# A change to a kernel

A Trainium2 kernel in raw Bass. Each change is traced through the code before it is run; then its result is given, and at the end why.

## The inputs

From the reference program:

~~~python
kernel_name = 'mk_xattn_ffn_d1_seqx_r2_69ca5d'
~~~

The reference program's inputs, by name, type and shape:

~~~text
x: float32 [1, 4096, 512]
ctx_768: float32 [1, 3202, 384]
mask_BxS_bf1: bool [1, 4096]
mask_BxS2_bf1: bool [1, 3202]
L0_xattn_Wq: float32 [512, 128]
L0_xattn_Wk: float32 [384, 128]
L0_xattn_Wv: float32 [384, 512]
L0_xattn_W_film_in: float32 [512, 1024]
L0_xattn_b_film_in: float32 [1024]
L0_xattn_W_film_out: float32 [512, 1024]
L0_xattn_b_film_out: float32 [1024]
L0_xattn_g_norm_in: float32 [512]
L0_xattn_b_norm_in: float32 [512]
L0_xattn_g_norm_out: float32 [512]
L0_xattn_b_norm_out: float32 [512]
L0_xattn_g_ffn: float32 [512]
L0_xattn_b_ffn: float32 [512]
L0_xattn_W1: float32 [512, 2048]
L0_xattn_b1: float32 [2048]
L0_xattn_W2: float32 [2048, 512]
L0_xattn_b2: float32 [512]
L0_xattn_log_dt: float32 [512]
L0_xattn_A_re: float32 [512, 64]
L0_xattn_A_im: float32 [512, 64]
L0_xattn_C_re: float32 [512, 64]
L0_xattn_C_im: float32 [512, 64]
L0_xattn_D_skip: float32 [512]
L0_xattn_mod_gate: float32 []
L0_ffn_w1: float32 [2048, 512]
L0_ffn_conv_w: float32 [2048, 1, 3]
L0_ffn_conv_b: float32 [2048]
L0_ffn_w2: float32 [512, 2048]
~~~

## The kernel

This version passes the check below. Parts that the changes do not touch are left out, as marked.

~~~python
import math
from contextlib import ExitStack
import numpy as np
import concourse.bass as bass
from concourse import mybir
F32 = mybir.dt.float32
BF16 = mybir.dt.bfloat16
F32R = mybir.dt.float32r
I32 = mybir.dt.int32
U8 = mybir.dt.uint8
ALU = mybir.AluOpType
ACT = mybir.ActivationFunctionType
AX = mybir.AxisListType
P = 128
T, D = 4096, 512
G, DV = 3202, 384
H, DH = 4, 32
# ... lines 18 to 21 left out
TILES = T // P
# ... lines 23 to 28 left out
SCALE = 1.0 / math.sqrt(DH)
SEGS = 22
SEG = -(-G // SEGS)
CAND = SEGS * 8
# ... lines 33 to 35 left out
BANK = 512
SCORE_CHUNKS = -(-G // BANK)
# ... lines 38 to 40 left out
    def sb(name, shape, dt=F32):
        return scope.enter_context(nc.sbuf_tensor(name, shape, dt))
# ... lines 43 to 45 left out
I8 = mybir.dt.int8
# ... lines 47 to 53 left out
def prepare(nc, sem, const, a, KT, mean, dram):
    scope, sb, ps = phase_scope(nc)
# ... lines 56 to 65 left out
    with scope:
# ... lines 67 to 115 left out
        with nc.Block() as block:
# ... lines 117 to 193 left out
            def _(pool):
# ... lines 195 to 199 left out
                def load_piece(m, k):
                    into = next_w[:, k] if m == 0 else next_w[:, k].rearrange("p (e d) -> p e d", e=4)
                    pool.dma_start(into, w1_p[k, :, :] if m == 0 else w2_p[k, :, :, :]).then_inc(s[f"next_in{k}"], 16)
# ... lines 203 to 415 left out
            def _(act):
                def std(q):
                    act.wait_ge(s["std_wanted"], q + 1)
                    nc.scalar.activation(rstd[:], mv[:, :, 1], ACT.Sqrt, bias=eps[:, 0:1]).then_inc(s["std_ready"], 1)
# ... lines 420 to 431 left out
                def copy_turned(q):
                    if q:
                        act.wait_ge(s["q_done"], q)
                    for c in range(DC):
                        act.wait_ge(s["x_turned"], DC * q + c + 1)
                        nc.scalar.activation(xtT[:, c, :], tp[:, c, :], ACT.Copy).then_inc(s["xtT_ready"], 1)
                def copy_product(q):
                    if q in FILMS:
                        if q:
                            act.wait_ge(s["film_stored"], 16 * (q // 2))
                        for c in range(VC):
                            u = bank_use(q, c)
                            act.wait_ge(s["mp_done"], u + 1)
                            nc.scalar.activation(film[:, c, :], mp[u % 2][:], ACT.Copy, scale=gate[:, 0:1]).then_inc(s["mp_read"], 1)
# ... lines 446 to 451 left out
                def sizes_of(m):
                    for k in range(PIECES):
                        act.wait_ge(s[f"next_in{k}"], 16 * (m + 1))
                        act.drain()
                        nc.scalar.activation(junk[:], next_w[:, k], ACT.Abs, accum_out=sizes[:, m, k:k + 1]).then_inc(s["sized"], 1)
# ... lines 457 to 460 left out
                def scale(m):
                    act.wait_ge(s["inverse_ready"], m + 1)
                    for k in range(PIECES):
                        nc.scalar.activation(next_w[:, k], next_w[:, k], ACT.Identity, scale=inverse[:, m:m + 1], bias=plus_round[:, 0:1]).then_inc(s["scaled"], 1)
                def finish(m):
                    for k in range(PIECES):
# ... lines 467 to 470 left out
                        nc.scalar.activation(rounded[:, i % 2], next_w[:, k], ACT.Identity, bias=minus_round[:, 0:1]).then_inc(s["rounded"], 1)
# ... lines 472 to 517 left out
                copy_turned(7)
# ... lines 519 to 521 left out
            def _(pe):
# ... lines 523 to 549 left out
                def product(q):
                    pe.wait_ge(s[f"ring_in{q % 2}"], 16 * (q // 2 + 1))
                    if q in FILMS:
                        for c in range(VC):
                            into = bank(bank_use(q, c))
                            for k in range(DC):
                                last = nc.tensor.matmul(into[:], lhsT=wvT[:, k, c * P:(c + 1) * P], rhs=ring[:, q % 2, k, :],
                                                        start=(k == 0), stop=(k == DC - 1))
                            last.then_inc(s["mp_done"], 1)
                    else:
                        into = bank(bank_use(q))
                        for k in range(DC):
                            last = nc.tensor.matmul(into[0:1, :], lhsT=offset[:, k:k + 1], rhs=ring[:, q % 2, k, :], start=(k == 0), stop=(k == DC - 1))
                        last.then_inc(s["mp_done"], 1)
                def total_size(m):
                    pe.wait_ge(s["sized"], PIECES * (m + 1))
                    into = bank(total_use(m))
                    for k in range(PIECES):
                        last = nc.tensor.matmul(into[:, 0:1], lhsT=every[:], rhs=sizes[:, m, k:k + 1], start=(k == 0), stop=(k == PIECES - 1))
# ... lines 569 to 581 left out
                    turn_x(q)
                    if q in TOTALS:
                        total_size(TOTALS.index(q))
                    product(q)
                    queries(q)
def attention(nc, sem, const, a, KT, dram):
    scope, sb, ps = phase_scope(nc)
    ident, ones = const["ident"], const["ones"]
    with scope:
        ctx = sb("ctx", [P, GC, DV])
        hidden = sb("hidden", [P, G], I8)
        S = sb("S", [P, 2, H, G])
        E = sb("E", [P, 2, G])
        attnT = sb("attnT", [P, 2, 4, P])
        q = sb("q", [P, 2, 2, H // 2, P], F32R)
        cand = sb("cand", [P, H, CAND])
        tops = sb("tops", [P, 2, H, TOP])
        tied = sb("tied", [P, H])
        below = sb("below", [P, H])
        count = sb("count", [P, H])
        expected = sb("expected", [P, H])
        zeros = sb("zeros", [P, H])
        sign_of_zero = sb("sign_of_zero", [P, H])
        flags = sb("flags", [1, H + 1])
        masked = sb("masked", [1, 1], I32)
        mrow = sb("mrow", [1, 1])
        tmask8 = sb("tmask8", [P, TILES], U8)
        tmask = sb("tmask", [P, TILES])
        nmax = sb("nmax", [P, H])
        etop = sb("etop", [P, H, TOP], BF16)
        den = sb("den", [P, H])
        lden = sb("lden", [P, H])
# ... lines 614 to 619 stand in the diff
        mask8 = E[:, 0, :].bitcast(U8)[:, 0:G]
        signs = E[:, 0, :].bitcast(BF16)[:, 0:G]
        s = {n: sem("attn_" + n) for n in (
            "ctx_in", "mask_in", "tmask_ready", "zeros_set", "zero_signed", "expected_set", "q_in0", "q_in1", "score_done", "score_copied", "below_ready", "counted",
            "flags_done", "flags_copied", "tops_final", "lden_ready", "ebias_ready", "e_ready", "e_used", "summed01", "summed02", "summed", "last_summed", "turned",
            "turn_copied", "times_done", "u_copied", "u_stored", "passed")}
        PAIRS_OF_HEADS = (slice(1, 3), slice(0, 4, 3))
        EARLY, LATE = (1, 2), (3, 0)
        GROUPS = 2 * SCORE_CHUNKS
        TURNS = SCORE_CHUNKS
        UNROLL = 4
        FIRST = 3
        STEADY = TILES - 4
        def live(n):
            return not isinstance(n, int) or 0 <= n < TILES
        def chunk(j):
            return slice(j * BANK, min((j + 1) * BANK, G))
        def pair_of(h):
            return 0 if h in EARLY else 1
        def bank(p, j):
            return (p * SCORE_CHUNKS + j) % 2
        with nc.Block() as block:
            @block.sync
            def _(sp):
# ... lines 644 to 653 left out
                sp.wait_ge(s["mask_in"], 32)
                sp.dma_start(ctx[:, 0:GC - 1, :], a["ctx"][0:(GC - 1) * P, :].rearrange("(k p) c -> p k c", p=P)).then_inc(s["ctx_in"], 16)
                sp.dma_start(ctx[0:GLAST, GC - 1, :], a["ctx"][(GC - 1) * P:G, :]).then_inc(s["ctx_in"], 16)
                with sp.Fori(0, TILES // 2 - 1) as i:
                    for b in range(2):
                        sp.wait_ge(s["score_done"], GROUPS * (2 * i + b + 1))
                        load_queries(2 * i + b + 2, b)
            @block.gpsimd
            def _(pool):
                nc.gpsimd.memset(zeros[:], 0.0).then_inc(s["zeros_set"], 1)
                nc.gpsimd.memset(expected[:], float(G - 2 * TOP + 1))
                pool.drain()
                pool.wait_ge(s["zero_signed"], 1)
                nc.gpsimd.tensor_tensor(expected[:], expected[:], sign_of_zero[:], ALU.subtract).then_inc(s["expected_set"], 1)
                def turn(n, b, last=False):
                    pool.wait_ge(s["lden_ready"], n + 1)
                    nc.gpsimd.tensor_tensor(ebias[:, b, :], nmax[:], lden[:], ALU.subtract).then_inc(s["ebias_ready"], 1)
                    pool.wait_ge(s["e_used"], H * n + 4)
                    for j in range(SCORE_CHUNKS):
                        nc.gpsimd.tensor_tensor(S[:, b, 0, chunk(j)], S[:, b, 0, chunk(j)], S[:, b, 1, chunk(j)],
                                                ALU.add).then_inc(s["summed01"], 1)
                    if last:
                        return
                    pool.drain()
                    pool.wait_ge(s["e_used"], H * n + 6)
                    for j in range(SCORE_CHUNKS):
                        nc.gpsimd.tensor_tensor(S[:, b, 0, chunk(j)], S[:, b, 0, chunk(j)], S[:, b, 2, chunk(j)],
                                                ALU.add).then_inc(s["summed02"], 1)
                    pool.drain()
                    for j in range(SCORE_CHUNKS):
                        nc.gpsimd.tensor_tensor(S[:, b, 0, chunk(j)], S[:, b, 0, chunk(j)], S[:, b, 3, chunk(j)],
                                                ALU.add).then_inc(s["summed"], 1)
                with pool.Fori(0, TILES // 2 - 1) as i:
                    for b in range(2):
                        turn(2 * i + b, b)
                turn(TILES - 2, 0)
                turn(TILES - 1, 1, last=True)
            @block.vector
            def _(dve):
# ... lines 693 to 702 left out
                def segments(n, b, h):
                    dve.wait_ge(s["score_copied"], GROUPS * n + SCORE_CHUNKS * (pair_of(h) + 1) + 2)
                    dve.sem_inc(s["passed"], 1)
                    with dve.If(any_masked > 0):
                        nc.vector.scalar_tensor_tensor(S[:, b, h, :], hidden[:], MASKED, S[:, b, h, :], ALU.mult, ALU.add)
                        dve.drain()
                    for k in range(SEGS):
                        nc.vector.max(cand[:, h, 8 * k:8 * k + 8], S[:, b, h, k * SEG:min((k + 1) * SEG, G)])
                def keep_top(n, b, h):
                    dve.wait_ge(s["e_ready"], H * n + h + 1)
                    nc.vector.scalar_tensor_tensor(S[:, b, h, :], S[:, b, h, :], tops[:, b, h, TOP - 1:TOP], E[:, h % 2, :],
                                                   ALU.is_ge, ALU.mult).then_inc(s["e_used"], 1)
                def exact(b, h):
                    src, rest = S[:, b, h, :], E[:, 0, :]
# ... lines 717 to 723 left out
                    nc.vector.tensor_tensor(rest, rest, S[:, b, h, :], ALU.is_equal)
                    dve.drain()
                    nc.vector.scalar_tensor_tensor(S[:, b, h, :], rest, LOWEST, S[:, b, h, :], ALU.mult, ALU.add)
                    dve.drain()
                def thresholds(b, heads):
                    dve.drain()
                    for r in range(TOP // 8):
                        for h in heads:
                            nc.vector.max(tops[:, b, h, 8 * r:8 * r + 8], cand[:, h, :])
                        dve.drain()
                        if r < TOP // 8 - 1:
                            for h in heads:
                                nc.vector.match_replace(cand[:, h, :], tops[:, b, h, 8 * r:8 * r + 8], cand[:, h, :], LOWEST)
                            dve.drain()
                    for h in heads:
                        nc.vector.tensor_scalar(tied[:, h:h + 1], tops[:, b, h, TOP - 2:TOP - 1], tops[:, b, h, TOP - 1:TOP], 2.0 ** -100, ALU.subtract, ALU.is_lt)
                    dve.drain()
                    for h in heads:
                        last = nc.vector.tensor_scalar(below[:, h:h + 1], tied[:, h:h + 1], BEYOND, tops[:, b, h, TOP - 1:TOP], ALU.mult, ALU.subtract)
                    last.then_inc(s["below_ready"], 1)
                def check(n, b):
                    dve.wait_ge(s["flags_copied"], n + 1)
                    dve.sem_inc(s["passed"], 1)
                    some = dve.value_load(flags[0:1, H:H + 1].bitcast(I32), min_val=0, max_val=2 ** 31 - 1)
                    with dve.If(some > 0):
                        for h in range(H):
                            this = dve.value_load(flags[0:1, h:h + 1].bitcast(I32), min_val=0, max_val=2 ** 31 - 1)
                            with dve.If(this > 0):
                                exact(b, h)
                    dve.sem_inc(s["tops_final"], 1)
                def turn(n, b, first=False):
                    segments(n, b, 1)
                    segments(n, b, 2)
                    if not first:
                        check(n - 1, 1 - b)
                    thresholds(b, EARLY)
                    if not first:
                        keep_top(n - 1, 1 - b, 0)
                        keep_top(n - 1, 1 - b, 1)
                        keep_top(n - 1, 1 - b, 2)
                        keep_top(n - 1, 1 - b, 3)
                    segments(n, b, 3)
                    segments(n, b, 0)
                    thresholds(b, LATE)
                dve.sem_inc(s["e_used"], 2)
                turn(0, 0, first=True)
                for n in range(1, FIRST):
                    turn(n, n % 2)
# ... lines 772 to 779 stand in the diff
                for j in range(SCORE_CHUNKS):
                    nc.vector.tensor_tensor(S[:, 1, 2, chunk(j)], S[:, 1, 2, chunk(j)], S[:, 1, 3, chunk(j)], ALU.add)
                dve.drain()
                dve.wait_ge(s["summed01"], SCORE_CHUNKS * TILES)
                for j in range(SCORE_CHUNKS):
                    nc.vector.tensor_tensor(S[:, 1, 0, chunk(j)], S[:, 1, 0, chunk(j)], S[:, 1, 2, chunk(j)], ALU.add).then_inc(s["last_summed"], 1)
            @block.scalar
            def _(act):
                act.sem_inc(s["score_copied"], 2)
                act.sem_inc(s["turn_copied"], 2)
                act.sem_inc(s["u_stored"], 16)
                act.sem_inc(s["u_copied"], 1)
                def copy_scores(n, b, p, j):
                    act.wait_ge(s["score_done"], GROUPS * n + SCORE_CHUNKS * p + j + 1)
                    w = chunk(j).stop - chunk(j).start
                    nc.scalar.activation(S[:, b, PAIRS_OF_HEADS[p], chunk(j)], score[bank(p, j)][:, :, 0:w], ACT.Copy).then_inc(s["score_copied"], 1)
                def count_kept(n, b, h):
                    act.drain()
# ... lines 798 to 803 stand in the diff
                    nc.scalar.activation(flags[0:1, 0:H], fp[0:1, 0:H], ACT.Copy, accum_out=flags[0:1, H:H + 1]).then_inc(s["flags_copied"], 1)
                def sums_of_exps(n, b):
                    act.wait_ge(s["tops_final"], n + 1)
                    nc.scalar.mul(nmax[:], tops[:, b, :, 0], -SCALE)
                    act.drain()
                    for h in range(H):
                        nc.scalar.activation(etop[:, h, :], tops[:, b, h, :], ACT.Exp, bias=nmax[:, h:h + 1], scale=SCALE,
                                             accum_out=den[:, h:h + 1])
                    act.drain()
                    nc.scalar.activation(lden[:], den[:], ACT.Ln, scale=float(H)).then_inc(s["lden_ready"], 1)
                def probabilities(n, b, h):
                    if h == 0:
                        act.wait_ge(s["ebias_ready"], n + 1)
                    act.wait_ge(s["e_used"], H * n + h + 1)
                    nc.scalar.activation(E[:, h % 2, :], S[:, b, h, :], ACT.Exp, bias=ebias[:, b, h:h + 1],
                                         scale=SCALE).then_inc(s["e_ready"], 1)
                def copy_turned(n, b, g):
                    act.wait_ge(s["turned"], TURNS * n + g + 1)
                    act.wait_ge(s["times_done"], TURNS * n + g + 1)
                    w = min(4, GC - 4 * g)
                    e = (TURNS * b + g) % 2
                    if g < TURNS - 1:
                        nc.scalar.activation(attnT[:, e], tp[e][:], ACT.Copy).then_inc(s["turn_copied"], 1)
                    else:
                        nc.scalar.activation(attnT[:, e, 0:w - 1, :], tp[e][:, 0:w - 1, :], ACT.Copy)
                        nc.scalar.activation(attnT[0:GLAST, e, w - 1, :], tp[e][0:GLAST, w - 1, :], ACT.Copy).then_inc(s["turn_copied"], 1)
                def copy_context(n):
                    act.wait_ge(s["times_done"], TURNS * (n + 1) + 2)
                    act.sem_inc(s["passed"], 1)
                    act.wait_ge(s["u_stored"], 16 * (n + 1))
                    act.sem_inc(s["passed"], 1)
                    nc.scalar.activation(u[:], up[:, 0:DV], ACT.Copy, scale=tmask[:, bass.ds(n, 1)]).then_inc(s["u_copied"], 1)
                    act.wait_ge(s["u_copied"], n + 2)
                    act.sem_inc(s["passed"], 1)
                    act.dma_start(dram["u"][bass.ts(n, P), :], u[:]).then_inc(s["u_stored"], 16)
                act.wait_ge(s["zeros_set"], 1)
                nc.scalar.activation(sign_of_zero[:], zeros[:], ACT.Sign, bias=zeros[:, 0:1]).then_inc(s["zero_signed"], 1)
                nc.scalar.preload_act_table_set("natural_log_exp_and_others")
                def turn(n, b):
                    if live(n - 1):
                        count_kept(n - 1, 1 - b, 0)
                    if live(n - 3):
                        copy_context(n - 3)
                    if live(n - 2):
                        copy_turned(n - 2, b, 0)
                    if live(n - 1):
                        copy_flags(n - 1)
                    if live(n):
                        copy_scores(n, b, 1, 0)
                    if live(n - 2):
                        copy_turned(n - 2, b, 1)
                    if live(n - 1):
                        sums_of_exps(n - 1, 1 - b)
                        probabilities(n - 1, 1 - b, 0)
                        probabilities(n - 1, 1 - b, 1)
                    if live(n - 2):
                        copy_turned(n - 2, b, 2)
                    if live(n):
                        copy_scores(n, b, 1, 1)
                    if live(n - 1):
                        probabilities(n - 1, 1 - b, 2)
                    if live(n - 2):
                        copy_turned(n - 2, b, 3)
                    if live(n - 1):
                        probabilities(n - 1, 1 - b, 3)
                    if live(n):
                        copy_scores(n, b, 1, 2)
                        copy_scores(n, b, 1, 3)
                    if live(n - 2):
                        copy_turned(n - 2, b, 4)
                    if live(n):
                        copy_scores(n, b, 1, 4)
                        copy_scores(n, b, 1, 5)
                        copy_scores(n, b, 1, 6)
                        count_kept(n, b, 1)
                        count_kept(n, b, 2)
                    if live(n - 2):
                        copy_turned(n - 2, b, 5)
                    if live(n + 1):
                        copy_scores(n + 1, 1 - b, 0, 0)
                        copy_scores(n + 1, 1 - b, 0, 1)
                        copy_scores(n + 1, 1 - b, 0, 2)
                        copy_scores(n + 1, 1 - b, 0, 3)
                        copy_scores(n + 1, 1 - b, 0, 4)
                        copy_scores(n + 1, 1 - b, 0, 5)
                        copy_scores(n + 1, 1 - b, 0, 6)
                    if live(n - 2):
                        copy_turned(n - 2, b, 6)
                    if live(n):
                        count_kept(n, b, 3)
                for n in range(-1, FIRST):
                    turn(n, n % 2)
                act.wait_ge(s["tmask_ready"], 1)
# ... lines 897 to 903 stand in the diff
            def _(pe):
                pe.sem_inc(s["times_done"], 2)
                def scores(n, b, p, j):
                    if p == 0 and j == 0:
                        pe.wait_ge(s[f"q_in{b}"], 16 * 4 * ((n - b) // 2 + 1) if isinstance(n, int) else 16 * 2 * (n - b) + 16 * 4)
                    if not isinstance(n, int) or n >= 2:
                        if p == 0:
                            pe.wait_ge(s["summed01"], SCORE_CHUNKS * (n - 2) + j + 1)
                            pe.wait_ge(s["summed02"], SCORE_CHUNKS * (n - 2) + j + 1)
                        else:
                            pe.wait_ge(s["summed"], SCORE_CHUNKS * (n - 2) + j + 1)
                    pe.wait_ge(s["score_copied"], GROUPS * n + SCORE_CHUNKS * p + j + 1)
                    w = chunk(j).stop - chunk(j).start
                    for part in range(2):
                        for e, h in enumerate((1, 2) if p == 0 else (0, 3)):
                            at = slice(h % 2 * 2 * DH, (h % 2 + 1) * 2 * DH)
                            last = nc.tensor.matmul(score[bank(p, j)][:, e, 0:w], lhsT=q[at, b, part, h // 2, :],
                                                    rhs=KT[at, h // 2, chunk(j)], start=(part == 0), stop=(part == 1))
                    last.then_inc(s["score_done"], 1)
                def flags(n):
                    pe.wait_ge(s["counted"], H * (n + 1))
                    if not live(n - 1):
                        pe.wait_ge(s["expected_set"], 1)
                    nc.tensor.matmul(fp[0:1, 0:H], lhsT=ones[:, 0:1], rhs=expected[:], start=True, stop=False)
                    nc.tensor.matmul(fp[0:1, 0:H], lhsT=ones[:, 0:1], rhs=count[:], start=False, stop=True).then_inc(s["flags_done"], 1)
                def turn_attention(n, b, g):
                    if isinstance(n, int) and n == TILES - 1:
                        pe.wait_ge(s["last_summed"], g + 1)
                    else:
                        pe.wait_ge(s["summed"], TURNS * n + g + 1)
                    pe.wait_ge(s["turn_copied"], TURNS * n + g + 1)
                    e = (TURNS * b + g) % 2
                    for c in range(4 * g, min(4 * g + 4, GC)):
                        w = P if c < GC - 1 else GLAST
                        last = nc.tensor.transpose(tp[e][0:w, c - 4 * g, :], S[:, b, 0, c * P:c * P + w], ident[:])
                    last.then_inc(s["turned"], 1)
                def times_context(n, b, g):
                    pe.wait_ge(s["turn_copied"], TURNS * n + g + 3)
                    if g == 0:
                        pe.wait_ge(s["u_copied"], n + 1)
                    e = (TURNS * b + g) % 2
                    for c in range(4 * g, min(4 * g + 4, GC)):
                        w = P if c < GC - 1 else GLAST
                        last = nc.tensor.matmul(up[:, 0:DV], lhsT=attnT[0:w, e, c - 4 * g, :], rhs=ctx[0:w, c, :],
                                                start=(c == 0), stop=(c == GC - 1))
                    last.then_inc(s["times_done"], 1)
                def turn(n, b):
                    if live(n):
                        scores(n, b, 1, 0)
                    if live(n - 1):
                        flags(n - 1)
                    if live(n - 2):
                        times_context(n - 2, b, 0)
                        turn_attention(n - 2, b, 2)
                    if live(n):
                        scores(n, b, 1, 1)
                    if live(n - 2):
                        turn_attention(n - 2, b, 3)
                    if live(n):
                        scores(n, b, 1, 2)
                    if live(n - 2):
                        times_context(n - 2, b, 1)
                    if live(n):
                        scores(n, b, 1, 3)
                    if live(n - 2):
                        turn_attention(n - 2, b, 4)
                        times_context(n - 2, b, 2)
                        turn_attention(n - 2, b, 5)
                    if live(n):
                        scores(n, b, 1, 4)
                        scores(n, b, 1, 5)
                    if live(n - 2):
                        turn_attention(n - 2, b, 6)
                    if live(n):
                        scores(n, b, 1, 6)
                    if live(n - 2):
                        times_context(n - 2, b, 3)
                        times_context(n - 2, b, 4)
                    if live(n + 1):
                        scores(n + 1, 1 - b, 0, 0)
                        scores(n + 1, 1 - b, 0, 1)
                        scores(n + 1, 1 - b, 0, 2)
                        scores(n + 1, 1 - b, 0, 3)
                        scores(n + 1, 1 - b, 0, 4)
                        scores(n + 1, 1 - b, 0, 5)
                        scores(n + 1, 1 - b, 0, 6)
                    if live(n - 2):
                        times_context(n - 2, b, 5)
                        times_context(n - 2, b, 6)
                    if live(n - 1):
                        turn_attention(n - 1, 1 - b, 0)
                        turn_attention(n - 1, 1 - b, 1)
                for n in range(-1, FIRST):
                    if n == 2:
                        pe.wait_ge(s["ctx_in"], 32)
                    turn(n, n % 2)
# ... lines 1000 to 1007 stand in the diff
    PIECE = 16
    with scope:
        u = sb("mod_u", [P, 2, DV])
        xt = sb("mod_xt", [P, 2, D])
        uT = sb("mod_uT", [P, 2, 2, VC, P], F32R)
        wf = sb("mod_wf", [P, VC, 2 * D])
        wf_parts = sb("mod_wf_parts", [P, 2, VC, 2 * D], F32R)
        wg = sb("mod_wg", [P, VC, D])
        wb = sb("mod_wb", [P, VC, D])
        gain = sb("mod_gain", [P, D])
        offset = sb("mod_offset", [P, D])
# ... lines 1019 to 1034 left out
        x_by_channel = X[:].rearrange("p c d -> p (c d)").rearrange("p (d c) -> p d c", c=TILES)
# ... lines 1036 to 1038 left out
        with nc.Block() as block:
            @block.sync
            def _(sp):
# ... lines 1042 to 1051 left out
                for n in range(2, TILES):
                    load(n // 2, n % 2)
            @block.gpsimd
            def _(pool):
# ... lines 1056 to 1081 left out
                def step(Q, at, level, first, w, to):
                    for part in range(2):
                        g.tensor_tensor(M[:, part, :, :, 0:w], Q[:, :, :, first:first + w],
                                        W[:, level, part, at].unsqueeze(1).unsqueeze(3).broadcast_to([P, 2, GP, w]), ALU.mult)
# ... lines 1086 to 1100 left out
            def _(dve):
# ... lines 1102 to 1123 left out
                nc.vector.tensor_tensor(wg[:], wf[:, :, 0:D], gain[:].unsqueeze(1).broadcast_to(every), ALU.mult).then_inc(s["wg_ready"], 1)
# ... lines 1125 to 1151 left out
            def _(act):
# ... lines 1153 to 1155 left out
                def root(m, b):
                    act.wait_ge(s["std_wanted"], 2 * m + b + 1)
                    nc.scalar.activation(rstd[:, b:b + 1], mv[:, b, 1:2], ACT.Sqrt, bias=eps2[:, 0:1], scale=1.0 + EPS).then_inc(s["std_ready"], 1)
# ... lines 1159 to 1217 left out
CHUNKS = TILES
# ... lines 1219 to 1221 left out
def s4d(nc, sem, const, a, W, root, powers, first_tables, X, dram):
    scope, sb, ps = phase_scope(nc)
# ... lines 1224 to 1233 left out
    BLOCK = POWERS
    BLOCKS = CHUNKS // BLOCK
    BOTH = 2 * GP
    with scope:
        Q = first_tables + [sb(f"s4_Q{k}", [P, 2, GP, P + 1]) for k in range(2, RING)]
        S = sb("s4_S", [P, 2, 2, CHUNKS + 1, BOTH])
# ... lines 1240 to 1242 left out
        turn = sb("s4_turn", [P, BLOCK, 2, 2, BOTH])
# ... lines 1244 to 1269 left out
        with nc.Block() as block:
# ... lines 1271 to 1306 left out
            def _(pool):
# ... lines 1308 to 1323 left out
                def chunk_turn(G):
                    if G:
                        pool.wait_ge(s["S_ready"], 2 * G)
# ... lines 1327 to 1340 left out
            def _(dve):
# ... lines 1342 to 1372 left out
                def carry(first, halves):
                    G = first // 2
# ... lines 1375 to 1386 left out
                    dve.wait_ge(s["turn_ready"], G + 1)
# ... lines 1388 to 1434 left out
            def _(act):
# ... lines 1436 to 1439 left out
                def copy_states(g, k):
                    act.wait_ge(s["U_turned"], UG * g + k + 1)
                    first = GP * (g % 2) + UP * k
                    for part in range(2):
                        last = nc.scalar.activation(S[:, g // 2 % 2, part, 1:CHUNKS + 1, first:first + UP].rearrange("p c (q k) -> p q k c", k=SIDE),
                                                    stp[:, :, part].rearrange("p q (k c) -> p q k c", k=SIDE), ACT.Copy,
                                                    scale=-1.0 if part else 1.0)
                    last.then_inc(s["U_copied"], 1)
                def gather(g):
# ... lines 1449 to 1462 left out
                    nc.scalar.activation(Krow[:, P - 1:P], ksp[:, 0:1], ACT.Identity, bias=skip[:, g:g + 1]).then_inc(s["K_row"], 1)
# ... lines 1464 to 1591 left out
def feed_forward(nc, sem, const, a, mean, dram, both, passed_on):
    scope, sb, ps = phase_scope(nc)
# ... lines 1594 to 1598 left out
    with scope:
# ... lines 1600 to 1630 left out
        steps = sb("ff_steps", [P, QUAD])
# ... lines 1632 to 1650 left out
        with nc.Block() as block:
# ... lines 1652 to 1759 left out
            def _(pool):
# ... lines 1761 to 1774 left out
                def bias(g):
# ... lines 1776 to 1804 left out
            def _(dve):
# ... lines 1806 to 1913 left out
                def turn(g):
# ... lines 1915 to 2034 left out
            def _(act):
# ... lines 2036 to 2044 left out
                def root(name, ready, g):
                    act.wait_ge(s[name + "_wanted"], QUAD + g if name == "sum" else g + 1)
                    nc.scalar.activation(rstd[name][:], mv[name][:, :, 1], ACT.Sqrt, bias=const["eps"][:, 0:1]).then_inc(s[ready], 1)
# ... lines 2048 to 2078 left out
                def turn(g):
                    for f in range(FC):
                        F = FC * g + f
                        if g == 0:
                            if f + 2 < FC:
                                high1(f + 2)
                            high2(f)
                        if F >= RING:
                            act.wait_ge(s["second_done"], F - RING + 1)
                        if F >= 2:
                            act.wait_ge(s["low_ready"], F - 1)
                        act.wait_ge(s["hidden"], F + 1)
                        nc.scalar.activation(whole[:, F % 2], fp[f % 2][:], ACT.Gelu, bias=b1[:, f:f + 1])
                        nc.scalar.activation(gelu[:, 0, F % RING], fp[f % 2][:], ACT.Gelu, bias=b1[:, f:f + 1]).then_inc(s["gelu_done"], 1)
                        if g + 1 < QUADS and f in TURN_U:
                            copy_u(g + 1, TURN_U.index(f))
                        if g and f in TURN_Q:
                            copy_q(g - 1, TURN_Q.index(f))
                        if g == 0 and f == FC - 1:
                            store_edges()
                        if g and f == 1:
                            root("out", "out_ready", g - 1)
                        if g and f == 6:
                            root("x", "x_root", g - 1)
                        if g + 1 < QUADS and f == 14:
                            root("sum", "sum_ready", g + 1)
                    if g + 1 < QUADS:
                        for k in range(QUAD):
                            copy_h(g + 1, k)
# ... lines 2108 to 2112 left out
                def first_root(k):
                    act.wait_ge(s["sum_wanted"], k + 1)
                    nc.scalar.activation(rstd["sum"][:, k:k + 1], mv["sum"][:, k, 1:2], ACT.Sqrt, bias=const["eps"][:, 0:1]).then_inc(s["sum_ready"], 1)
# ... lines 2116 to 2144 left out
            def _(pe):
# ... lines 2146 to 2219 left out
                def turn(g):
                    for f in range(FC):
                        F = FC * g + f
                        first(F)
                        if f >= 2:
                            second(F - 2)
                        if g + 1 < QUADS:
                            if f in TURN_U:
                                turn_u(g + 1, TURN_U.index(f))
                            if f in FILM:
                                film(g + 1, FILM.index(f))
                        if g and f in TURN_Q:
                            turn_q(g - 1, TURN_Q.index(f))
                    if g + 1 < QUADS:
                        turn_h(g + 1, 0)
                        turn_h(g + 1, 1)
                    second(FC * g + FC - 2)
                    if g + 1 < QUADS:
                        turn_h(g + 1, 2)
                        turn_h(g + 1, 3)
                    second(FC * g + FC - 1)
# ... lines 2241 to 2289 left out
def bit_feed_forward(nc, sem, const, a, mean, dram, out, both, passed_on):
    scope, sb, ps = phase_scope(nc)
    FC = HID // P
    JC = FC // 2
    STEP = BIT_STEP
# ... lines 2295 to 2302 left out
    with scope:
# ... lines 2304 to 2319 left out
        step = sb("bf_step", [P, QUAD])
# ... lines 2321 to 2323 left out
        scale = sb("bf_scale", [P, 2, STEP])
# ... lines 2325 to 2347 left out
        with nc.Block() as block:
# ... lines 2349 to 2437 left out
            def _(dve):
# ... lines 2439 to 2508 left out
                v.tensor_tensor(rows_of_x[:], qin[:], rowstep[:].unsqueeze(1).broadcast_to([P, DC, STEP + 2]), ALU.mult).then_inc(s["dequantised"], 1)
# ... lines 2510 to 2532 left out
            def _(act):
# ... lines 2534 to 2540 left out
                def first_tap(i):
# ... lines 2542 to 2546 left out
                    for e in range(2):
                        f = 2 * j + e
                        last = nc.scalar.activation(conv[:, j % DEEP, e, 0:w], hp[i % 2][:, e, 0:w], ACT.Identity, bias=tap_bias[:, f:f + 1],
                                                    scale=taps[:, f, 0:1])
# ... lines 2551 to 2563 left out
                def copy_scale(n):
# ... lines 2565 to 2567 left out
                    nc.scalar.activation(scale[:, n % 2, 0:QUAD * rows(n)], step_rows[:, 0:QUAD * rows(n)], ACT.Copy).then_inc(s["scale_ready"], 1)
                def round_up(n, j):
                    act.wait_ge(s["scaled"], JC * n + j + 1)
                    nc.scalar.activation(part(n, j), part(n, j), ACT.Identity, bias=rounding[:, 0:1]).then_inc(s["raised_up"], 1)
                def round_down(n, j):
# ... lines 2573 to 2577 left out
                    nc.scalar.activation(gq[:, n % 2, 2 * j:2 * j + 2, 0:QUAD * rows(n)], part(n, j), ACT.Identity,
                                         bias=rounding[:, 1:2]).then_inc(s["rounded"], 1)
# ... lines 2580 to 2688 left out
        def sb(name, shape, dt=F32):
            return whole.enter_context(nc.sbuf_tensor(name, shape, dt))
# ... lines 2691 to 2790 left out
~~~

## The check

Each version is built for the chip and then run in the instruction-level simulator with its race detector on. The run must end, and the outputs must be finite and agree with the reference within bounds. A version can fail by a data race, a semaphore race, a deadlock, NaN or inf, wrong values, a read of memory that it has not written, or a refusal by the build. The simulator fills memory that was never written with NaN and refuses most reads of bytes that still belong to an earlier tile.

## Change 1, to the kernel above

~~~diff
--- before.py
+++ after.py
@@ -614,6 +614,8 @@
         ebias = sb("ebias", [P, 2, H])
         u = sb("u", [P, DV])
         score = [ps(f"score{k}", [P, 2, BANK]) for k in range(2)]
+        one_sign = sb("one_sign", [P, 1], BF16)
+        last_signs = one_sign[:].broadcast_to([P, G])
         tp = [ps(f"turn{k}", [P, 4, P]) for k in range(2)]
         up = ps("up", [P, BANK])
         fp = ps("fp", [P, BANK])
@@ -772,8 +774,18 @@
                 with dve.Fori(0, STEADY // UNROLL) as i:
                     for j in range(UNROLL):
                         turn(UNROLL * i + FIRST + j, (FIRST + j) % 2)
-                turn(TILES - 1, 1)
+                segments(TILES - 1, 1, 1)
+                segments(TILES - 1, 1, 2)
+                check(TILES - 2, 0)
+                thresholds(1, EARLY)
+                segments(TILES - 1, 1, 3)
+                segments(TILES - 1, 1, 0)
+                thresholds(1, LATE)
+                keep_top(TILES - 2, 0, 0)
+                keep_top(TILES - 2, 0, 1)
+                keep_top(TILES - 2, 0, 2)
                 check(TILES - 1, 1)
+                keep_top(TILES - 2, 0, 3)
                 for h in range(H):
                     keep_top(TILES - 1, 1, h)
                 dve.drain()
@@ -798,6 +810,11 @@
                     act.wait_ge(s["e_used"], H * n + 1)
                     act.wait_ge(s["below_ready"], 2 * n + (1 if h in EARLY else 2))
                     nc.scalar.activation(signs, S[:, b, h, :], ACT.Sign, bias=below[:, h:h + 1],
+                                         accum_out=count[:, h:h + 1]).then_inc(s["counted"], 1)
+                def count_last(h):
+                    act.drain()
+                    act.wait_ge(s["below_ready"], 2 * (TILES - 1) + (1 if h in EARLY else 2))
+                    nc.scalar.activation(last_signs, S[:, 1, h, :], ACT.Sign, bias=below[:, h:h + 1],
                                          accum_out=count[:, h:h + 1]).then_inc(s["counted"], 1)
                 def copy_flags(n):
                     act.wait_ge(s["flags_done"], n + 1)
@@ -897,7 +914,40 @@
                 with act.Fori(0, STEADY // UNROLL) as i:
                     for j in range(UNROLL):
                         turn(UNROLL * i + FIRST + j, (FIRST + j) % 2)
-                for n in range(TILES - 1, TILES + 3):
+                n = TILES - 1
+                count_kept(n - 1, 0, 0)
+                copy_context(n - 3)
+                copy_turned(n - 2, 1, 0)
+                copy_flags(n - 1)
+                for j in range(SCORE_CHUNKS):
+                    copy_scores(n, 1, 1, j)
+                sums_of_exps(n - 1, 0)
+                probabilities(n - 1, 0, 0)
+                probabilities(n - 1, 0, 1)
+                copy_turned(n - 2, 1, 1)
+                count_last(1)
+                copy_turned(n - 2, 1, 2)
+                count_last(2)
+                copy_turned(n - 2, 1, 3)
+                count_last(3)
+                probabilities(n - 1, 0, 2)
+                copy_turned(n - 2, 1, 4)
+                count_last(0)
+                probabilities(n - 1, 0, 3)
+                copy_flags(n)
+                sums_of_exps(n, 1)
+                probabilities(n, 1, 0)
+                copy_turned(n - 2, 1, 5)
+                probabilities(n, 1, 1)
+                copy_turned(n - 2, 1, 6)
+                copy_context(n - 2)
+                copy_turned(n - 1, 0, 0)
+                probabilities(n, 1, 2)
+                copy_turned(n - 1, 0, 1)
+                probabilities(n, 1, 3)
+                for g in range(2, TURNS):
+                    copy_turned(n - 1, 0, g)
+                for n in range(TILES + 1, TILES + 3):
                     turn(n, n % 2)
                 act.wait_ge(s["u_stored"], 16 * (TILES + 1))
             @block.tensor
@@ -1000,8 +1050,33 @@
                 with pe.Fori(0, STEADY // UNROLL) as i:
                     for j in range(UNROLL):
                         turn(UNROLL * i + FIRST + j, (FIRST + j) % 2)
-                for n in range(TILES - 1, TILES + 2):
-                    turn(n, n % 2)
+                n = TILES - 1
+                scores(n, 1, 1, 0)
+                flags(n - 1)
+                for j in range(1, SCORE_CHUNKS):
+                    scores(n, 1, 1, j)
+                times_context(n - 2, 1, 0)
+                turn_attention(n - 2, 1, 2)
+                turn_attention(n - 2, 1, 3)
+                times_context(n - 2, 1, 1)
+                turn_attention(n - 2, 1, 4)
+                times_context(n - 2, 1, 2)
+                turn_attention(n - 2, 1, 5)
+                turn_attention(n - 2, 1, 6)
+                times_context(n - 2, 1, 3)
+                times_context(n - 2, 1, 4)
+                flags(n)
+                times_context(n - 2, 1, 5)
+                times_context(n - 2, 1, 6)
+                turn_attention(n - 1, 0, 0)
+                turn_attention(n - 1, 0, 1)
+                for g in range(TURNS):
+                    times_context(n - 1, 0, g)
+                    if g + 2 < TURNS:
+                        turn_attention(n - 1, 0, g + 2)
+                turn_attention(n, 1, 0)
+                turn_attention(n, 1, 1)
+                turn(TILES + 1, 0)
 def modulate(nc, sem, const, a, W, root_table, powers, first_tables, X, dram):
     scope, sb, ps = phase_scope(nc)
     GP = PART // 2
~~~

### Trace

1. The hunks, in the diff's order.
 - Allocation: `one_sign` [P,1] BF16 and its step-0 view `last_signs` [P,G]. PSUM allocations are unchanged.
 - Vector tail: tile 31's `segments`/`thresholds` move ahead of `keep_top(30,*)`, and `check(31)` sits before `keep_top(30,3)`. This touches `E`, `tops`, `below`, `cand`, `e_used`, `tops_final`.
 - Scalar: new `count_last`, writing `last_signs` and `count`, incrementing `counted`.
 - Scalar tail: tiles 31 and 32 are written out by hand, then `turn(n, n % 2)` for n = 33, 34.
 - Tensor tail: the same for n = 31, 32, then `turn(TILES + 1, 0)`. It touches `tp`, `attnT`, `S`, `up`, `turned`, `times_done`.

2. Is `last_signs` a sound operand? It is an SBUF output of 2 bytes per partition whose address repeats G times. Nobody reads the value; only `accum_out=count[...]` matters. Every write to it comes from the Scalar engine, with `act.drain()` before each one. Growth is a few bytes. The Trainium skill page on DMA warns about repeated destinations for a DMA, which this is not. No printed line refuses it, though a builder refusal cannot be ruled out entirely.

3. `count_last` drops the `e_used` wait. Does anything else need it? In `count_kept` that wait guarded `E[:,0]`, since `signs` lives there. `count_last` does not touch `E`. It reads `below[h]` after `below_ready` reaches 63 (EARLY) or 64 (LATE). It reads `S[:,1,h]`, written by the same engine and drained. Overwriting `count` for tile 31 follows `copy_flags(30)`, which waits `flags_done` >= 31, so `flags(30)` has read the old counts. Closed.

4. Does `check(31)` collide in `E[:,0]`? `exact` uses `E[:,0]` as scratch. `keep_top(30,2)`, its last reader for tile 30, is earlier on Vector. The next writer is `probabilities(31,0)`, which comes after `sums_of_exps(31)`, waiting `tops_final` >= 32. `probabilities(30,3)` and `keep_top(30,3)` use `E[:,1]`. Lines 717 to 723 are left out; the printed ones touch only half 0. No conflict with another engine appears; on Vector, though, no drain stands between `keep_top(30,2)`'s read of `E[:,0]` and `exact`'s first write there.

5. Can the tail stall around `check(31)`? It needs `flags_copied` 32. Scalar reaches `copy_flags(31)` after `probabilities(30,3)`, waiting `e_used` >= 124; `keep_top(30,1)` gives 2+120+2 = 124. Tensor reaches `flags(31)` after `times_context(29,4)`, needing `turn_copied` 203+4+3 = 210, given by `copy_turned(29,4)` (2+203+5), which Scalar issues before `count_last(0)`. `counted` reaches 128 there. Afterwards `keep_top(30,3)` makes `e_used` 126, which releases Pool's `summed02` for tile 30, and `ebias_ready` 32 follows from `lden_ready` 32. No cycle.

6. Are `nmax`, `lden` and `flags` overwritten early? `sums_of_exps(31)` follows `probabilities(30,0)`, which waited `ebias_ready` >= 31, so Pool had read tile 30's values. `copy_flags(31)` follows `sums_of_exps(30)`, which waited `tops_final` 31, so `check(30)` had loaded its flags. Both close.

7. Rotation for tiles 29 and 30. For tile 29, b = 1, e = (7+g)%2; `turn_attention(29,1,6)` waits `turn_copied` 210, met by copy 4. For tile 30, b = 0: `turn_attention(30,0,0)` waits 211, met by `copy_turned(29,5)`, which read `tp[0]` ((7+5)%2), and it writes `tp[0]`. `times_context(30,0,0)` waits 213 and `u_copied` 31, given by `copy_context(29)`. The loop `g` = 0..6 pairs with Scalar's `copy_turned(n - 1, 0, g)`. Consistent.

8. Tile 31. `turn_attention(n, 1, 0)` writes `tp[(7+0)%2]` = `tp[1]`, and `turn_attention(n, 1, 1)` writes `tp[0]`. Next comes `turn(TILES + 1, 0)`. TILES = 4096/128 = 32, so n = 33. The removed loop called `turn(n, n % 2)`, hence b = 1. Is b = 0 harmless? Inside, `live(31)` holds and the calls are `times_context(31, 0, g)` and `turn_attention(31, 0, g)`, so e = g%2, not (7+g)%2, and the transposes read `S[:, 0, 0]`, tile 30's half. Scalar still runs `turn(33, 33 % 2)`, thus `copy_turned(31, 1, g)` with e = (7+g)%2. The two engines disagree on every slot.

9. What orders the mismatched accesses? `times_context(31,0,0)` waits `turn_copied` >= 217+3 = 220, meaning `copy_turned(31,1,0)` is done; that one wrote `attnT[:,1]`. The matmuls read `attnT[:,0]`. Scalar's `copy_turned(31,1,1)` writes `attnT[:,0]` and waits `turned` >= 219 and `times_done` >= 219. `times_done` is 2+7*31 = 219 once tile 30 is finished, and `turned` is 219 after `turn_attention(31,1,1)`. Neither wait includes `times_context(31,0,0)`. So the Tensor read and the Scalar write of `attnT[:,0]` are unordered.

10. PSUM has the same fault. `turn_attention(31,0,2)` waits `turn_copied` >= 220, only copy 0, and writes `tp[0]`. `copy_turned(31,1,1)` reads `tp[0]`, and its increment to 221 is not awaited. Write and read of one bank are unordered; the Trainium skill's PSUM page says that two engines on one bank and quadrant at once collide, and the hardware does not arbitrate.

11. Do counts stall first? The semaphore targets do not depend on b, so `turned`, `turn_copied` and `times_done` advance as before. The run would reach its end, with tile 31's context built from tile 30's sums and swapped slots: finite wrong values.

12. Ranking: the missing order on `attnT[:,0]` and `tp[0]` exists whatever the timing and is met as tile 31 is consumed, before any output comparison. The wrong numbers of tile 31 come behind it. The step-0 output of `last_signs` is the small remaining doubt about the build. A data race is expected as the first failure.

Verdict before the run: it fails with a data race (chance of passing: 3 in 100).

### Result

The version was refused by the build.

~~~text
AssertionError: Activation output 0 (one_sign): the access pattern [[1, 128], [0, 3202]] ([step, count] pairs, steps in elements) names some elements more than once. No semaphore wait can go between two writes of one instruction, and bass does not define which of them stays (an accumulating DMA loses additions). Name each element once, or split the instruction into several, each waiting for the one before to complete.
  line 2808, in xattn_ffn: attention(nc, sem, const, a, KT, dram)
  line 798, in attention: @block.scalar
  line 928, in _: count_last(1)
  line 817, in count_last: nc.scalar.activation(last_signs, S[:, 1, h, :], ACT.Sign, bias=below[:, h:h + 1],
~~~

## Trying a fix

The message refuses the output of `nc.scalar.activation(last_signs, ...)` in `count_last(1)`: `[[1, 128], [0, 3202]]` is the step-0 view of the two-byte `one_sign`, one element per partition written 3202 times. The added `last_signs = one_sign[:].broadcast_to([P, G])` set it off. A repair that keeps one activation per head needs 3202 distinct elements that nobody else uses then. `E` is still busy, which is why the change avoided it. `KT[:, 0, 0:G]` serves: only `scores` reads `KT` here, and `copy_scores(31, 1, 1, 6)` has waited `score_done` >= 448, its last increment, before `count_last(1)`. It needs no new space. Likely no left-out line reads `KT` afterwards. Steps 8 to 10 name a second fault, `turn(TILES + 1, 0)` against Scalar's `33 % 2`; the buffer index must be 1.

~~~diff
--- before.py
+++ after.py
@@ -615,6 +615,5 @@
         u = sb("u", [P, DV])
         score = [ps(f"score{k}", [P, 2, BANK]) for k in range(2)]
-        one_sign = sb("one_sign", [P, 1], BF16)
-        last_signs = one_sign[:].broadcast_to([P, G])
+        last_signs = KT[:, 0, 0:G]
         tp = [ps(f"turn{k}", [P, 4, P]) for k in range(2)]
         up = ps("up", [P, BANK])
@@ -1077,5 +1076,5 @@
                 turn_attention(n, 1, 0)
                 turn_attention(n, 1, 1)
-                turn(TILES + 1, 0)
+                turn(TILES + 1, 1)
 def modulate(nc, sem, const, a, W, root_table, powers, first_tables, X, dram):
     scope, sb, ps = phase_scope(nc)
~~~

Each sign now has its own element, and Scalar's wait at 448 orders every matmul read of `KT` before the first such write. With index 1, Tensor and Scalar agree on `attnT`, `tp` and tile 31's half of `S`; no semaphore target moves. The remaining risks are the dtype and later use of `KT`, whose allocation is not printed, and a fault in the reordered tail that the refusal hid. The traced counts all close, so a pass is expected. Chance of passing: 85 in 100.

The patched version gave wrong values.

~~~text
output 0 (1, 4096, 512): relative error 2.449e-01 (under 2e-2 is asked for); farthest at (0, 3768, 451): 10.450681686401367 for -6.172891139984131
~~~

### A second try, on top of the first

The first fault is gone: the build and both race checks let the run end, and another fault that the refusal hid now shows. Row 3768 lies in tile 29 (3712 to 3839). Tiles 29 and 31 share `S[:, 1]`. The change issues every `scores(31, 1, 1, j)` before `turn_attention(29, 1, 2)` to `turn_attention(29, 1, 6)`, and Scalar's loop copies them into heads 0 and 3. So `S[:, 1, 0, chunk(g)]` holds tile 31's scores when tile 29's sums should be transposed. `scores` waits only for `summed`, not for the transposes; `turn` relied on Tensor's order. A repair must put `turn_attention(29, 1, g)` before `scores(31, 1, 1, g)` for g = 2 to 6, and interleave Scalar's `copy_turned` to free slots. A new wait alone would stall that order.

~~~diff
--- before.py
+++ after.py
@@ -919,17 +919,22 @@
                 copy_turned(n - 2, 1, 0)
                 copy_flags(n - 1)
-                for j in range(SCORE_CHUNKS):
-                    copy_scores(n, 1, 1, j)
+                copy_scores(n, 1, 1, 0)
+                copy_turned(n - 2, 1, 1)
+                copy_turned(n - 2, 1, 2)
+                copy_scores(n, 1, 1, 1)
+                copy_turned(n - 2, 1, 3)
+                copy_scores(n, 1, 1, 2)
+                copy_scores(n, 1, 1, 3)
+                copy_turned(n - 2, 1, 4)
+                copy_scores(n, 1, 1, 4)
+                copy_scores(n, 1, 1, 5)
+                copy_scores(n, 1, 1, 6)
                 sums_of_exps(n - 1, 0)
                 probabilities(n - 1, 0, 0)
                 probabilities(n - 1, 0, 1)
-                copy_turned(n - 2, 1, 1)
                 count_last(1)
-                copy_turned(n - 2, 1, 2)
                 count_last(2)
-                copy_turned(n - 2, 1, 3)
                 count_last(3)
                 probabilities(n - 1, 0, 2)
-                copy_turned(n - 2, 1, 4)
                 count_last(0)
                 probabilities(n - 1, 0, 3)
@@ -1053,14 +1058,18 @@
                 scores(n, 1, 1, 0)
                 flags(n - 1)
-                for j in range(1, SCORE_CHUNKS):
-                    scores(n, 1, 1, j)
                 times_context(n - 2, 1, 0)
                 turn_attention(n - 2, 1, 2)
+                scores(n, 1, 1, 1)
                 turn_attention(n - 2, 1, 3)
+                scores(n, 1, 1, 2)
                 times_context(n - 2, 1, 1)
+                scores(n, 1, 1, 3)
                 turn_attention(n - 2, 1, 4)
                 times_context(n - 2, 1, 2)
                 turn_attention(n - 2, 1, 5)
+                scores(n, 1, 1, 4)
+                scores(n, 1, 1, 5)
                 turn_attention(n - 2, 1, 6)
+                scores(n, 1, 1, 6)
                 times_context(n - 2, 1, 3)
                 times_context(n - 2, 1, 4)
~~~

Tensor's order is again the one inside `turn`, so each chunk of tile 29 is transposed before its score can be copied over it. The new risk is a deadlock: `scores(31, 1, 1, 6)` needs `copy_turned(29, 1, 4)` and copy 4 of the scores, and Scalar issues both without needing anything later. All scores are still copied before `probabilities(30, 0, 2)`, as Vector's order demands. A later use of `KT` remains a small doubt. Chance of passing: 90 in 100.

The patched version passed the check.

The pass bears out that each chunk of tile 29's sums must be transposed before tile 31's score for head 0 is copied over that chunk; the patched version was not run on a chip. It cures the step-0 output, the buffer index and the overwritten chunks. Index 1 was never tested alone. The patch gives up the `count_last` calls between copies 1 to 4 of tile 29; all four now stand between copies 4 and 5. `S[:, 0, 1]`, after `summed01` >= 217, could also take the signs. The first try guessed at left-out lines for `KT`. "`scores` waits only for `summed`" is false: it also waits for `score_copied`, and on pair 0 it waits for `summed01` and `summed02` in place of `summed`, and for `q_in` on the first chunk. "A repair must put" each transpose before the matmuls of `scores` is too strict: those matmuls write PSUM, and it is Scalar's copy into `S` that must come after the transpose.

## Why change 1 failed

The build's rule, stated by the message, is that one instruction's output names each element once, whether or not anybody reads it. Before the change `signs` kept it, with G separate elements in `E[:, 0]`.

The second rule is that a chunk of head 0 in a half of `S`, which holds the old tile's sums, may take new scores only once that chunk has been transposed. The loop body `turn` kept it by issuing `turn_attention(n - 2, b, g)` before `scores(n, b, 1, g)` for chunks 2 to 6.

On a chip. The build refuses this version, so no program exists and nothing reaches a chip.

The trace in hindsight. Step 2 went wrong. It described the output exactly, "whose address repeats G times", then set it aside with "No printed line refuses it" and with the remark that the Trainium skill's warning is about a DMA. It assumed that a write nobody reads is legal whatever its pattern. The printed `broadcast_to([P, G])` in the output position of `activation` showed the repeated element, and the DMA page's reason, that no wait can go between two writes of one DMA, fits one compute instruction equally.

Steps 8 to 10 read `turn(TILES + 1, 0)` rightly as a fault of its own. The first try mended it together with the output, so no run showed it alone. Step 12 ranked it first, though a build refusal precedes any simulated access.

Step 7 checked the `tp` and `attnT` slots of tile 29 and missed its data in `S`. This was the fault that the wrong values of the first try showed. The waits do not save the data: `scores(31, 1, 1, 6)` waits until copies 0 to 4 of the scores are done, and `turn_attention(29, 1, 3)` and the later ones need `copy_turned(29, 1, 1)`, which Scalar issues after all seven copies. So chunks 2 to 6 were overwritten in an enforced order, a wrong result without a race. The first try's forecast repeated the slip: it took counts that close as proof that the data was right.

To carry over. When a change sends an instruction's unwanted output to a dummy tensor, write out the output's [step, count] pairs: an output that names an element more than once, as a step of 0 with a count above 1 does, is refused by the build even if nothing reads the result.
